# A change to a kernel

A Trainium2 kernel in raw Bass. Each change is traced through the code before it is run; then its result is given, and at the end why.

## The inputs

From the reference program:

~~~python
kernel_name = 'mk_adaln_d1_jaxref_r8_11a09c'
~~~

The reference program's inputs, by name, type and shape:

~~~text
L0_attn_x: float32 [8, 1024, 128]
L0_attn_mask: int32 [4, 256]
L0_attn_Wq: float32 [128, 128]
L0_attn_bq: float32 [128]
L0_attn_Wk: float32 [128, 128]
L0_attn_bk: float32 [128]
L0_attn_Wv: float32 [128, 128]
L0_attn_bv: float32 [128]
L0_attn_Wo: float32 [128, 128]
L0_attn_bo: float32 [128]
L0_ffn_gate_w: float32 [8, 128]
L0_ffn_lb_bias: float32 [8]
L0_ffn_expert_gate_w: float32 [8, 64, 128]
L0_ffn_expert_up_w: float32 [8, 64, 128]
L0_ffn_expert_down_w: float32 [8, 128, 64]
L0_ffn_shared_gate_w: float32 [128, 128]
L0_ffn_shared_up_w: float32 [128, 128]
L0_ffn_shared_down_w: float32 [128, 128]
L0_c: float32 [8, 128]
L0_wmod: float32 [128, 768]
~~~

## The kernel

This version passes the check below. Parts that the changes do not touch are left out, as marked.

~~~python
from contextlib import ExitStack
import concourse.bass as bass
from concourse import mybir
F32 = mybir.dt.float32
F32R = mybir.dt.float32r
BF16 = mybir.dt.bfloat16
ALU = mybir.AluOpType
ACT = mybir.ActivationFunctionType
AX_X = mybir.AxisListType.X
ts = bass.ts
P = 128
CPB = 8
HEADS, HD = 16, 8
HV = HD + 1
FV = HEADS * HV
KVW = HEADS * HD * HV
THIRDS = [(0, 6), (6, 11), (11, 16)]
UNITS = 5
MASKED_OUT = -1.0e30
LN_EPS = 1e-5
MOST = 3.0e38
ABOVE = 3.4e38
def at(b, c, lag):
    while lag > c:
        b, c = b - 1, c + CPB
    return b, c - lag, b * CPB + (c - lag)
def adaln_block(nc, x_in, wq, bq, wk, bk, wv, bv, wo, bo, gate_w, lb_bias, eg_w, eu_w, ed_w,
                sg_w, su_w, sd_w, cond, wmod, out):
    B, S, D = x_in.shape
    E, I, _ = eg_w.shape
    NCH = B * S // P
    assert D == P and S == CPB * P and E * I == (UNITS - 1) * P and D == HEADS * HD
    XCH = NCH + 2
    TILES = B * 2
    with ExitStack() as ctx:
        def sb(name, shape, dt=F32):
            return ctx.enter_context(nc.sbuf_tensor(name, shape, dt))
        def bank(name):
            return ctx.enter_context(nc.psum_tensor(name, [P, 512], F32))
        def sem(name):
            return ctx.enter_context(nc.semaphore(name))
        x_all = sb("x_all", [P, XCH * P])
# ... lines 43 to 55 left out
        ident = sb("ident", [P, P])
# ... lines 57 to 64 left out
        def ss(name, shape, dt=F32):
            return setup.enter_context(nc.sbuf_tensor(name, shape, dt))
# ... lines 67 to 74 left out
        def sr(name, shape, dt=F32):
            return router.enter_context(nc.sbuf_tensor(name, shape, dt))
# ... lines 77 to 83 left out
        def sa(name, shape, dt=F32):
            return attention.enter_context(nc.sbuf_tensor(name, shape, dt))
        w_qkv = sa("w_qkv", [P, 3 * P])
        w_o = sa("w_o", [P, P])
        w_o_ga = sa("w_o_ga", [P, P])
# ... lines 89 to 102 left out
        ones_b = sa("ones_b", [P, P], BF16)
# ... lines 104 to 109 left out
        gabo_parts = sa("gabo_parts", [P, B * D], BF16)
# ... lines 111 to 136 left out
        valT = sa("valT", [P, 2, P])
# ... lines 138 to 148 left out
        ps_q = bank("ps_q")
        ps_i = bank("ps_i")
# ... lines 151 to 172 left out
        def split_row(dve, part, row, rows, n, done, base):
            for k in range(3):
                src = row if k == 0 else rest
                nc.vector.tensor_copy(part(k), src[0:rows, 0:n]).then_inc(done, 1)
                dve.wait_ge(done, base + 2 * k + 1)
                if k < 2:
                    nc.vector.tensor_copy(hop[0:rows, 0:n], part(k)).then_inc(done, 1)
                    dve.wait_ge(done, base + 2 * k + 2)
                    nc.vector.tensor_tensor(rest[0:rows, 0:n], src[0:rows, 0:n], hop[0:rows, 0:n],
                                            ALU.subtract).then_inc(s["rest_done"], 1)
                    rest_count[0] += 1
                    dve.wait_ge(s["rest_done"], rest_count[0])
# ... lines 185 to 187 left out
        SH = UNITS - 1
        UPR = 2 * UNITS
        PARTS = (0, NCH - CPB, NCH)
        CHOICE_OPS = 14
        ROUTER_OPS = 2 * CHOICE_OPS + 9
        def unit(i):
            return (i, SH) if i < 2 else divmod(i - 2, SH)
        def pair_par(c):
            return ((c - 1) // 2 + 1) % 2 if c else 0
        def pair_cols(b, c):
            if isinstance(b, int):
                step_no = b * CPB + c
                return (0 if step_no + 2 < NCH else 2), (4 if step_no >= 6 else 2)
            return 0, 4
        def stat_before(pair):
            if isinstance(pair, int):
                return sum(2 if p < 4 or p > NCH // 2 else 4 for p in range(pair))
            return 4 * pair - 8
        def valid(n):
            return not isinstance(n, int) or 0 <= n < NCH
        def wait_count(eng, name, value, cap=None):
            if isinstance(value, int):
                if cap is not None:
                    value = min(value, cap)
                if value <= 0:
                    return
            eng.wait_ge(s[name], value)
        @block.sync
        def _(sp):
            def load(dst, src, done):
                sp.dma_start(dst, src).then_inc(done, 16)
            x_rows = x_in.rearrange("b (c p) d -> b p c d", p=P)
            out_rows = out.rearrange("b (t c p) d -> b t p c d", p=P, c=4)
            def x_batch(b):
                return x_all[:, ts(b, CPB * P)].rearrange("p (c d) -> p c d", d=D)
# ... lines 223 to 261 left out
        def _(pool):
            n = [0]
            def made(ins, wait=True):
                ins.then_inc(s["const_ident"], 1)
                n[0] += 1
                if wait:
                    pool.wait_ge(s["const_ident"], n[0])
            made(nc.gpsimd.memset(ident[:], 0.0))
            made(nc.gpsimd.affine_select(out=ident[:], in_=ident[:], compare_op=ALU.not_equal, fill=1.0,
                                         base=0, pattern=[[-1, P]], channel_multiplier=1))
            def norm_factors(pair, par, lo, hi):
                if isinstance(pair, int) and pair == 0:
                    pool.wait_ge(s["dve_const"], 2)
                pool.wait_ge(s["agg_done"], stat_before(pair) + hi - lo)
                wait_count(pool, "ln_done", pair)
                nc.gpsimd.tensor_tensor(ve[:, lo:hi], agg[:, par, lo:hi, 1], eps[:, lo:hi], ALU.add)\
                    .then_inc(s["ve_done"], 1)
                pool.wait_ge(s["ve_done"], pair + 1)
# ... lines 280 to 288 left out
            def step(b, c):
                _, c2, n2 = at(b, c, 2)
                if not isinstance(n2, int) or 0 <= n2 < NCH:
                    pool.wait_ge(s["elu_done"], n2 + 1)
                    pool.wait_ge(s["v_done"], n2 + 1)
                    if not isinstance(n2, int) or n2 >= 2:
                        pool.wait_ge(s["C_done"], 3 * n2 - 3)
                    k_b = qk[:, c2 % 4, P:2 * P].rearrange("p (h d o) -> p h d o", h=HEADS, o=1)
                    v_b = v_aug[:, c2 % 4].rearrange("p h (o m) -> p h o m", o=1)
                    shape = [P, HEADS, HD, HV]
                    nc.gpsimd.tensor_tensor(kv[:, c2 % 2, :].rearrange("p (h d m) -> p h d m", h=HEADS, d=HD),
                                            k_b.broadcast_to(shape), v_b.broadcast_to(shape),
                                            ALU.mult).then_inc(s["kv_done"], 1)
                if c % 2 == 1 and (not isinstance(b, int) or b * CPB + c - 1 <= NCH + 4):
                    lo, hi = pair_cols(b, c - 1)
                    norm_factors(b * 4 + c // 2 + 1, (c // 2 + 1) % 2, lo, hi)
                b3, c3, n = at(b, c, 3)
                if valid(n) and c3 < CPB - 1:
                    pool.wait_ge(s["s_read"], 7 * b3 + c3 + 1)
                    wait_count(pool, "inter_done", 7 * b3 + c3 - 1)
                    nc.gpsimd.tensor_tensor(s_bd[:, c3 % 2, :], s_full[:], head_mask[:], ALU.mult)\
                        .then_inc(s["sbd_done"], 1)
                b8, c8, u = at(b, c, 8)
                if valid(u):
                    pool.wait_ge(s["h2T_done"], u + 1)
                    if not isinstance(b8, int) or b8 > 0:
                        pool.wait_ge(h2_stored[c8 // 4], b8 * 32)
                    nc.gpsimd.tensor_tensor(lo_w[:, c8, :], h2T_w[:, c8 % 2, :], hi_w[:, c8, :].bitcast(F32),
                                            ALU.subtract).then_inc(s["h2w_free"], 1)
            norm_factors(0, 0, 0, 2)
            made(nc.gpsimd.tensor_copy(ident_b[:], ident[:]))
            made(nc.gpsimd.memset(tri[:], 1.0))
            made(nc.gpsimd.affine_select(out=tri[:], in_=tri[:], compare_op=ALU.is_ge, fill=0.0,
# ... lines 322 to 334 left out
            made(nc.gpsimd.iota(order[:], pattern=[[-1, E]], base=E, channel_multiplier=0,
                                allow_small_or_imprecise_dtypes=True))
            made(nc.gpsimd.memset(x_all[:, NCH * P:], 0.0))
            nc.gpsimd.memset(ones_f[:], 1.0).then_inc(s["const_all"], 1)
            for c in range(CPB):
# ... lines 340 to 342 left out
                    step(b, c)
            for c in range(CPB):
                step(B, c)
            for n in range(2):
                pool.wait_ge(s["hi_done"], n + 1)
                nc.gpsimd.tensor_tensor(hid_lo[:, n, :], hid[:, n, :], hid_hi[:, n, :].bitcast(F32),
                                        ALU.subtract).then_inc(s["lo_done"], 1)
        @block.tensor
        def _(pe):
            mm = nc.tensor.matmul
            pe.wait_ge(c_loaded, 32)
            pe.wait_ge(s["const_ident"], 2)
            nc.tensor.transpose(ps_t[:, 0:B], cond_sb[:], ident[0:B, 0:B]).then_inc(s["setup_pe"], 1)
            pe.wait_ge(s["setup_dve"], 3)
            for k in (0, 1, 3, 4, 5):
                last = mm(ps_a[:, k * B:(k + 1) * B], wmod_sb[:, ts(k, D)], condT[:, 2, :], start=True, stop=True)
            last.then_inc(s["setup_pe"], 1)
            last = mm(ps_q[0:B, 0:D], condT[:, 2, :], wmod_sb[:, ts(2, D)], start=True, stop=True)
            last.then_inc(s["setup_pe"], 1)
            pe.wait_ge(s["setup_act"], 3)
            pe.wait_ge(w_loaded, 128)
            pe.wait_ge(s["dve_const"], 1)
            pe.wait_ge(s["setup_dve"], 10)
            def step(b, c):
                _, c1, r = at(b, c, 1)
                if valid(r):
                    pe.wait_ge(s["hT_done"], r + 1)
                    wait_count(pe, "elu_done", r)
                    wait_count(pe, "v_done", r)
                    mm(ps_a[:, 0:3 * P], ones_b[:], bias_parts[:], start=True, stop=False)
                    mm(ps_a[:, 0:3 * P], hT[:, c1 % 2, :], w_qkv[:], start=False, stop=True)\
                        .then_inc(s["qkv_done"], 1)
                _, c3, q = at(b, c, 3)
                _, c5, v = at(b, c, 5)
                if valid(q):
                    pe.wait_ge(s["elu_done"], q + 1)
                if valid(q) or valid(v):
                    wait_count(pe, "qT_done", q, NCH)
                    wait_count(pe, "valT_done", v)
                if valid(q):
                    nc.tensor.transpose(ps_q[:, 0:P], qk[:, c3 % 4, 0:P], ident[:]).then_inc(s["qT_ps"], 1)
                if valid(v):
                    pe.wait_ge(s["norm_done"], v + 1)
                    nc.tensor.transpose(ps_q[:, P:2 * P], val[:, c5 % 2, :], ident[:]).then_inc(s["valT_ps"], 1)
                _, c0, a = at(b, c, 0)
                _, c8, u = at(b, c, 8)
                if valid(u):
                    pe.wait_ge(s["xn2_done"], u + 1)
                    wait_count(pe, "hT_done", a, NCH)
                    wait_count(pe, "logits_done", u)
                    nc.tensor.transpose(ps_t[:, 128:256], xn2[:, c8 % 2, :], ident[:]).then_inc(s["xn2T_ps"], 1)
                b3, c3, n = at(b, c, 3)
                if valid(n):
                    pe.wait_ge(s["kv_done"], n + 1)
                    for k, (h0, h1) in enumerate(THIRDS):
                        wait_count(pe, "qm_done", 3 * n - 2 + k)
                        w = HD * HV
                        mm(ps_c[k][:, 0:(h1 - h0) * w], tri[:], kv[:, c3 % 2, h0 * w:h1 * w],
                           start=True, stop=True).then_inc(s["C_done"], 1)
                    if c3 < CPB - 1:
                        wait_count(pe, "s_read", 7 * b3 + c3)
                        mm(ps_s[:, 0:FV], qk[:, c3 % 4, P:2 * P], v_aug[:, c3 % 4].rearrange("p h m -> p (h m)"),
                           start=(c3 == 0), stop=True, skip_group_check=True).then_inc(s["ktv_done"], 1)
                if valid(a):
                    pe.wait_ge(s["xn_done"], a + 1)
                    wait_count(pe, "hT_done", a)
                wait_count(pe, "logits_done", u)
                if valid(u):
                    pe.wait_ge(s["h2T_done"], u + 1)
                if valid(a):
                    nc.tensor.transpose(ps_t[:, 0:P], xn[:, c0 % 2, :], ident[:]).then_inc(s["xnT_done"], 1)
                if valid(u):
                    mm(ps_t[:, 256:256 + E], h2T_w[:, c8 % 2, :], rwT[:], start=True, stop=True)\
                        .then_inc(s["logits_ps"], 1)
                b5, c5, m = at(b, c, 5)
                if valid(m) or valid(n):
                    wait_count(pe, "x1_done", m)
                    wait_count(pe, "add_done", 7 * b3 + max(c3 - 1, 0), 7 * B)
                if valid(m):
                    pe.wait_ge(s["valT_done"], m + 1)
                    pe.wait_ge(s["woga_done"], b5 + 1)
                    mm(ps_i[:, 256:384], ones_b[:], gabo_parts[:, ts(b5, D)], start=True, stop=False)
                    mm(ps_i[:, 256:384], valT[:, c5 % 2, :], w_o_ga[:], start=False, stop=True)\
                        .then_inc(s["y_done"], 1)
                if valid(n) and c3 > 0:
                    pe.wait_ge(s["qT_done"], n + 1)
                    pe.wait_ge(s["sbd_done"], 7 * b3 + c3)
                    mm(ps_i[:, 0:FV], qT[:, c3 % 2, :], s_bd[:, (c3 - 1) % 2, :],
                       start=True, stop=True).then_inc(s["inter_done"], 1)
            step(0, 0)
            pe.wait_ge(w2_loaded, 128)
            nc.tensor.transpose(ps_i[:, 384:384 + E], raw_r[:], ident[0:E, 0:E])
            for bank_, shared, raw in ((ps_c[0], 0, raw_g), (ps_c[1], 1, raw_u), (ps_c[2], 2, raw_d)):
                for u in range(UNITS):
                    src = raw[:, u, :] if raw is not raw_d else raw_d[:, ts(u, P)]
                    dst = bank_[:, ts(u, P)] if u < UNITS - 1 else ps_i[:, ts(shared, P)]
                    last = nc.tensor.transpose(dst, src, ident[:])
            last.then_inc(s["setup_pe"], 1)
            step(0, 1)
            pe.wait_ge(s["const_all"], 1)
            pe.wait_ge(s["setup_dve"], 14)
            for half, bank_ in enumerate((ps_q, ps_s)):
                for b in range(4):
                    last = mm(bank_[:, ts(b, D)], spread[:, 4 * half + b, :], g8[:], start=True, stop=True)
            last.then_inc(s["setup_pe"], 1)
            step(0, 2)
            pe.wait_ge(s["setup_act"], 5)
            pe.wait_ge(s["setup_dve"], 16)
            for c in range(3, CPB):
                if c == 5:
                    pe.wait_ge(gabo_moved, 48)
                step(0, c)
            with pe.Fori(1, B) as b:
                for c in range(CPB):
                    step(b, c)
            for c in range(CPB):
                step(B, c)
            pe.wait_ge(s["qm_done"], 3 * NCH)
            pe.wait_ge(s["x1_done"], NCH)
            pe.wait_ge(s["add_done"], 7 * B)
            pe.wait_ge(s["s_read"], 7 * B)
            pe.wait_ge(s["logits_done"], NCH)
            for h in range(2):
                pe.wait_ge(h2_stored[h], 32 * (B - 1))
            def three(out_ps, w_hi, w_lo, x_hi, x_lo, start, stop):
                mm(out_ps, w_hi, x_hi, start=start, stop=False, skip_group_check=True)
                mm(out_ps, w_lo, x_hi, start=False, stop=False, skip_group_check=True)
                return mm(out_ps, w_hi, x_lo, start=False, stop=stop, skip_group_check=True)
            def gate_up(n, i, b):
                t, u = unit(i)
                j = i % 2
                tile = b * 2 + t
                x_hi = h2_hi[:, bass.ds(tile * 512, 512)]
                x_lo = h2_lo[:, bass.ds(tile * 512, 512)]
                wait_count(pe, "silu_done", n - 1)
                last = three(ps_g[j % 2][:], gw_hi[:, u, :], gw_lo[:, u, :], x_hi, x_lo, True, u == UNITS - 1)
                if u < UNITS - 1:
                    pe.wait_ge(s["selT_done"], tile + 1)
                    last = mm(ps_g[j % 2][:], pick[:, u].rearrange("e a i -> e (a i)"), selT[:, t, :],
                              start=False, stop=True, skip_group_check=True)
                last.then_inc(s["g_done"], 1)
                wait_count(pe, "hid_done", n - 1)
                three(ps_u[j % 2][:], uw_hi[:, u, :], uw_lo[:, u, :], x_hi, x_lo, True, True)\
                    .then_inc(s["u_done"], 1)
            def down(n, u, out_no, ob, j, first, last_):
                if isinstance(n, int) and n == 0:
                    pe.wait_ge(s["dwlo_done"], 1)
                pe.wait_ge(s["hi_done"], n + 1)
                if first:
                    wait_count(pe, "osb_done", out_no - 1)
                mm(ps_o[ob][:], dw_hi[:, u, :], hid_hi[:, j % 2, :], start=first, stop=False, skip_group_check=True)
                mm(ps_o[ob][:], dw_lo[:, u, :], hid_hi[:, j % 2, :], start=False, stop=False, skip_group_check=True)
                pe.wait_ge(s["lo_done"], n + 1)
                mm(ps_o[ob][:], dw_hi[:, u, :], hid_lo[:, j % 2, :], start=False, stop=last_,
                   skip_group_check=True).then_inc(s["down_done"], 1)
            def back(out_no, ob):
                pe.wait_ge(s["osb_done"], out_no + 1)
                wait_count(pe, "fin_done", out_no)
                for j in range(4):
                    last = nc.tensor.transpose(ps_x[:, ts(j, P)], o_sb[:, ob, ts(j, P)], ident[:])
                last.then_inc(s["back_done"], 1)
            def choice(no, t):
                pe.wait_ge(s["selw_done"], no + 1)
                wait_count(pe, "selT_done", no)
                for j in range(4):
                    last = nc.tensor.transpose(ps_m[:].bitcast(BF16)[0:E, ts(j, P)], sel_w[:, t, ts(j, E)], ident_b[:])
                last.then_inc(s["selT_ps"], 1)
            choice(0, 0)
# ... lines 511 to 513 left out
            def expert_row(b, first_row, last_row):
                for i in range(UPR):
                    n = b * UPR + i
                    t, u = unit(i)
                    if first_row and i == 2:
                        pe.wait_ge(s["dwhi_done"], 1)
                        pe.wait_ge(s["dwlo_done"], 2)
                    down(n, u, b * 2 + t, t, i, u == SH, u == SH - 1)
                    if i < UPR - 2:
                        gate_up(n + 2, i + 2, b)
                    elif not last_row:
                        gate_up(n + 2, i + 2 - UPR, b + 1)
                    if first_row and i == 1:
                        pe.wait_ge(s["router"], ROUTER_OPS)
                        mm(ps_m[:, 0:2 * E], ones_f[:], tot[:], start=True, stop=True).then_inc(s["tot_ps"], 1)
                    if i == 0 and not first_row:
                        back(b * 2 - 1, 1)
                    if i == 6:
                        back(b * 2, 0)
                    if u == 2 and not last_row:
                        choice(b * 2 + 2 + t, t)
            expert_row(0, True, False)
            for h in range(2):
                pe.wait_ge(h2_stored[h], 32 * B)
            with pe.Fori(1, B - 1) as b:
                expert_row(b, False, False)
            expert_row(B - 1, False, True)
            back(TILES - 1, 1)
        @block.scalar
        def _(act):
            A = nc.scalar.activation
# ... lines 545 to 547 left out
            act.wait_ge(s["setup_pe"], 2)
            A(modT[:, 0:2, :].rearrange("p k b -> p (k b)"), ps_a[:, 0:2 * B], ACT.Copy)
            A(modT[:, 3:6, :].rearrange("p k b -> p (k b)"), ps_a[:, 3 * B:6 * B], ACT.Copy)\
                .then_inc(s["setup_act"], 1)
            act.wait_ge(s["setup_pe"], 3)
            A(g_raw[:], ps_q[0:B, 0:D], ACT.Copy).then_inc(s["setup_act"], 1)
            act.wait_ge(s["setup_dve"], 4)
            def xn1(b, c):
                a_b, a_c, a = b, c, b * CPB + c
                if c == CPB:
                    a_b, a_c, a = b + 1, 0, (b + 1) * CPB
                if isinstance(a, int) and a >= NCH:
                    return
                pair = b * 4 + c // 2
                act.wait_ge(s["ln_done"], pair + 1)
                wait_count(act, "xnT_done", a - 1)
                par, col = (c // 2) % 2, c % 2
                A(xn[:, a_c % 2, :], x_all[:, ts(a, P)], ACT.Identity, bias=nmr[:, par, col:col + 1],
                  scale=rstd[:, par, col:col + 1]).then_inc(s["xn_done"], 1)
            def second_norm(b, c):
                _, c7, w = at(b, c, 7)
                if not valid(w):
                    return
                j = c7 % 2
                pair = b * 4 + (c - 1) // 2 + 1 if c else b * 4
                act.wait_ge(s["ln_done"], pair + 1)
                wait_count(act, "xn2T_ps", w - 1)
                par = pair_par(c)
                A(xn2[:, j, :], x_all[:, ts(w, P)], ACT.Identity, bias=nmr[:, par, 2 + j:3 + j],
                  scale=rstd[:, par, 2 + j:3 + j]).then_inc(s["xn2_done"], 1)
            def step(b, c):
                _, c1, r = at(b, c, 1)
                if valid(r):
                    act.wait_ge(s["qkv_done"], r + 1)
                    bk_, ck_, _ = at(b, c, 5)
                    wait_count(act, "ktv_done", 7 * bk_ + min(ck_ + 1, 7))
                    wait_count(act, "kv_done", r - 3)
                    A(v_aug[:, c1 % 4, :, 0:HD], ps_a[:, 2 * P:3 * P].rearrange("p (h m) -> p h m", m=HD),
                      ACT.Copy).then_inc(s["v_done"], 1)
                    wait_count(act, "elu_done", r - 1)
                    A(e_qk[:, c1 % 2, :], ps_a[:, 0:2 * P], ACT.Exp, bias=neg1[:]).then_inc(s["exp_done"], 1)
                _, c3, q = at(b, c, 3)
                b5, c5, v = at(b, c, 5)
                if valid(v):
                    act.wait_ge(s["valT_ps"], v + 1)
                if valid(q):
                    act.wait_ge(s["qT_ps"], q + 1)
                    wait_count(act, "inter_done", 7 * b5 + c5)
                    A(qT[:, c3 % 2, :], ps_q[:, 0:P], ACT.Copy).then_inc(s["qT_done"], 1)
                if valid(v):
                    wait_count(act, "y_done", v - 1)
                    A(valT[:, c5 % 2, :], ps_q[:, P:2 * P], ACT.Copy).then_inc(s["valT_done"], 1)
                b8, c8, u = at(b, c, 8)
                if valid(u):
                    act.wait_ge(s["xn2T_ps"], u + 1)
                    if c8 == 0:
                        A(mod2[:], modT[:, 3:5, bass.ds(b8, 1)].rearrange("p k o -> p (k o)"), ACT.Copy)\
                            .then_inc(s["mod2_done"], 1)
                        act.wait_ge(s["mod2_done"], b8 + 1)
                    if not isinstance(b8, int) or b8 > 0:
                        act.wait_ge(h2_stored[c8 // 4], b8 * 32)
                    act.wait_ge(s["h2w_free"], u + 1)
                    A(h2T_w[:, c8 % 2, :], ps_t[:, 128:256], ACT.Identity, bias=mod2[:, 0:1], scale=mod2[:, 1:2])
                    A(hi_w[:, c8, :], ps_t[:, 128:256], ACT.Identity, bias=mod2[:, 0:1],
                      scale=mod2[:, 1:2]).then_inc(s["h2T_done"], 1)
                b3, c3, n = at(b, c, 3)
                if valid(n) and c3 < CPB - 1:
                    act.wait_ge(s["ktv_done"], 7 * b3 + c3 + 1)
                    wait_count(act, "sbd_done", 7 * b3 + c3)
                    A(s_full[:], ps_s[:, 0:FV], ACT.Copy).then_inc(s["s_read"], 1)
                _, c0, a = at(b, c, 0)
                if valid(a) and c == 0:
                    A(mod1[:], modT[:, 0:2, bass.ds(b, 1)].rearrange("p k o -> p (k o)"), ACT.Copy)\
                        .then_inc(s["mod1_done"], 1)
                    act.wait_ge(s["mod1_done"], b + 1)
                if not valid(a):
                    second_norm(b, c)
                if valid(u):
                    act.wait_ge(s["logits_ps"], u + 1)
                if valid(a):
                    act.wait_ge(s["xnT_done"], a + 1)
                    wait_count(act, "qkv_done", a - 1)
                    A(hT[:, c0 % 2, :], ps_t[:, 0:P], ACT.Identity, bias=mod1[:, 0:1],
                      scale=mod1[:, 1:2]).then_inc(s["hT_done"], 1)
                if valid(u):
                    A(logits[:, ts(u, E)], ps_t[:, 256:256 + E], ACT.Copy).then_inc(s["logits_done"], 1)
                xn1(b, c + 1)
                if valid(a):
                    second_norm(b, c)
            xn1(0, 0)
            step(0, 0)
            act.wait_ge(s["setup_pe"], 4)
            for hi, bank_, k in ((gw_hi, ps_c[0], 0), (uw_hi, ps_c[1], 1)):
                A(hi[:, 0:UNITS - 1, :].rearrange("p u d -> p (u d)"), bank_[:], ACT.Copy)
                A(hi[:, UNITS - 1, :], ps_i[:, ts(k, P)], ACT.Copy)
            A(dw[:, UNITS - 1, :], ps_i[:, 2 * P:3 * P], ACT.Copy)
            A(dw_hi[:, UNITS - 1, :], ps_i[:, 2 * P:3 * P], ACT.Copy)
            A(rwT[:], ps_i[:, 384:384 + E], ACT.Copy).then_inc(s["setup_act"], 1)
            step(0, 1)
            A(dw[:, 0:UNITS - 1, :].rearrange("p u d -> p (u d)"), ps_c[2][:], ACT.Copy)
            act.wait_ge(s["setup_pe"], 5)
            A(ga_bc[:, 0:512], ps_q[:], ACT.Copy)
            A(ga_bc[:, 512:1024], ps_s[:], ACT.Copy).then_inc(s["setup_act"], 1)
            for c in range(2, CPB):
                step(0, c)
            with act.Fori(1, B) as b:
                for c in range(CPB):
                    step(b, c)
            def exp_of(part):
                act.wait_ge(s["router"], part * CHOICE_OPS + 1)
                cols = slice(PARTS[part] * E, PARTS[part + 1] * E)
                A(gl[1][:, cols], gl[0][:, cols], ACT.Exp, scale=-1.0).then_inc(s["logits_exp"], 1)
            for c in range(CPB):
                step(B, c)
                if c == 1:
                    exp_of(0)
            exp_of(1)
            A(gb_row[:], gbT[:, 0:1], ACT.Copy).then_inc(s["gbrow_done"], 1)
            def silu(n, j):
                act.wait_ge(s["g_done"], n + 1)
                wait_count(act, "hid_done", n - 1)
                A(silu_g[:, j % 2, :], ps_g[j % 2][:], ACT.Silu).then_inc(s["silu_done"], 1)
            def hidden_hi(n, j):
                act.wait_ge(s["hid_done"], n + 1)
                wait_count(act, "down_done", n - 1)
                A(hid_hi[:, j % 2, :], hid[:, j % 2, :], ACT.Copy).then_inc(s["hi_done"], 1)
            def out(out_no, ob, downs, gb):
                act.wait_ge(s["down_done"], downs)
                wait_count(act, "back_done", out_no if ob == 1 else out_no - 1)
                A(o_sb[:, ob, :], ps_o[ob][:], ACT.Identity, scale=gb)\
                    .then_inc(s["osb_done"], 1)
            def choice(no, t, reads):
                act.wait_ge(s["selT_ps"], no + 1)
                wait_count(act, "g_done", reads)
                A(selT[:, t, :], ps_m[0:E, 0:256].bitcast(BF16), ACT.Copy).then_inc(s["selT_done"], 1)
            choice(0, 0, 0)
            silu(0, 0)
            choice(1, 1, 0)
            silu(1, 1)
            def expert_row(b, first_row, last_row):
                for i in range(UPR):
                    n = b * UPR + i
                    t, u = unit(i)
                    if i == 1 and not first_row:
                        act.wait_ge(s["osb_done"], b * 2)
                    if first_row and i == 2:
                        act.wait_ge(s["wm_done"], 1)
                        A(dw_hi[:, 0:SH, :], dw[:, 0:SH, :], ACT.Copy).then_inc(s["dwhi_done"], 1)
                    hidden_hi(n, i)
                    if not (first_row and i == 0) and (i < UPR - 1 or not last_row):
                        silu(n + 1, i + 1)
                    if i == 0 and not first_row:
                        out(b * 2 - 1, 1, n, gb_row[:])
                    if i == 1 and not first_row:
                        A(gb_row[:], gbT[:, bass.ds(b, 1)], ACT.Copy).then_inc(s["gbrow_done"], 1)
                    if i == 6:
                        act.wait_ge(s["gbrow_done"], b + 1)
                        out(b * 2, 0, n, gb_row[:])
                    if u == 3 and not last_row:
                        choice(b * 2 + 2 + t, t, n + 1)
            expert_row(0, True, False)
            with act.Fori(1, B - 1) as b:
                expert_row(b, False, False)
            expert_row(B - 1, False, True)
            out(TILES - 1, 1, UPR * B, gb_row[:])
        @block.vector
        def _(dve):
            V = nc.vector
            V.memset(neg1[:], -1.0)
            V.memset(ones_b[:], 1.0)
            V.memset(v_aug[:], 1.0)
            V.memset(bias_parts[:], 0.0)
            V.memset(gabo_parts[:], 0.0).then_inc(s["dve_const"], 1)
            V.memset(minus_1[:], -1.0).then_inc(s["h2w_free"], 2)
            V.memset(eps[:], LN_EPS)
            V.memset(half_m[:], -0.5).then_inc(s["dve_const"], 1)
            def statistics(cols, chunks):
                for col, chunk in zip(cols, chunks):
                    V.bn_stats(st[:, col, :], x_all[:, chunk]).then_inc(s["stat_done"], 1)
            def mean_var(par, lo, hi):
                for col in range(lo, hi):
                    V.bn_aggr(agg[:, par, col, :], st[:, col, :]).then_inc(s["agg_done"], 1)
            def step(b, c):
                is_reg = not isinstance(b, int)
                no = b * CPB + c
                _, c1, r = at(b, c, 1)
                b3, c3, n = at(b, c, 3)
                b4, c4, v = at(b, c, 4)
                b5, c5, m = at(b, c, 5)
                if valid(r):
                    dve.wait_ge(s["exp_done"], r + 1)
                    wait_count(dve, "kv_done", r - 3)
                    wait_count(dve, "ktv_done", 7 * b5 + min(c5 + 1, 7))
                    wait_count(dve, "qT_ps", r - 3)
                    V.scalar_tensor_tensor(out=qk[:, c1 % 4, :], in0=e_qk[:, c1 % 2, :], scalar=1.0,
                                           in1=ps_a[:, 0:2 * P], op0=ALU.min, op1=ALU.max).then_inc(s["elu_done"], 1)
                def times_q(k):
                    if valid(n):
                        h0, h1 = THIRDS[k]
                        rows = (h1 - h0) * HD
                        dve.wait_ge(s["C_done"], 3 * n + k + 1)
                        V.tensor_tensor(prod[:, h0 * HD * HV:h1 * HD * HV].rearrange("p (r m) -> p r m", m=HV),
                                        ps_c[k][:, 0:rows * HV].rearrange("p (r m) -> p r m", m=HV),
                                        qk[:, c3 % 4, h0 * HD:h1 * HD].rearrange("p (r o) -> p r o", o=1)
                                        .broadcast_to([P, rows, HV]), ALU.mult).then_inc(s["qm_done"], 1)
                num = (nd if c4 > 0 else red)[:].rearrange("p (h m) -> p h m", m=HV)
                wait_count(dve, "red_done", min(n, NCH) if isinstance(n, int) else n)
                times_q(0)
                if valid(v):
                    wait_count(dve, "add_done", 7 * b4 + c4)
                    wait_count(dve, "rec_done", v)
                    V.tensor_scalar(den[:], num[:, :, HD], 1e-6, None, ALU.add).then_inc(s["den_done"], 1)
                times_q(1)
                if valid(v):
                    dve.wait_ge(s["den_done"], v + 1)
                    wait_count(dve, "norm_done", v)
                    V.reciprocal(rec[:], den[:]).then_inc(s["rec_done"], 1)
                times_q(2)
                if valid(v):
                    dve.wait_ge(s["rec_done"], v + 1)
                    wait_count(dve, "valT_ps", v - 1)
                    V.tensor_tensor(val[:, c4 % 2, :].rearrange("p (h m) -> p h m", m=HD), num[:, :, 0:HD],
                                    rec[:].rearrange("p (h o) -> p h o", o=1).broadcast_to([P, HEADS, HD]),
                                    ALU.mult).then_inc(s["norm_done"], 1)
                def attention_out():
                    if not valid(m):
                        return
                    dve.wait_ge(s["y_done"], m + 1)
                    if valid(n) and c3 > 0:
                        dve.wait_ge(s["inter_done"], 7 * b3 + c3)
                    V.tensor_tensor(x_all[:, ts(m, P)], ps_i[:, 256:384], x_all[:, ts(m, P)], ALU.add)\
                        .then_inc(s["x1_done"], 1)
                    if c5 == CPB - 1 and (is_reg or b < B):
                        V.tensor_tensor(w_o_ga[:], w_o[:], ga_bc[:, ts(b, D)], ALU.mult).then_inc(s["woga_done"], 1)
                def sum_over_d():
                    if not valid(n):
                        return
                    dve.wait_ge(s["qm_done"], 3 * n + 3)
                    if c4 == 0:
                        wait_count(dve, "norm_done", n)
                    V.tensor_reduce(red[:].rearrange("p (h m) -> p h m", m=HV),
                                    prod[:].rearrange("p (h d m) -> p h m d", d=HD, m=HV), AX_X, ALU.add)\
                        .then_inc(s["red_done"], 1)
                pairs = c % 2 == 0 and (is_reg or no <= NCH + 4)
                sum_over_d()
                attention_out()
                if pairs:
                    lo, hi = pair_cols(b, c)
                    pair = b * 4 + c // 2 + 1
                    dve.wait_ge(s["agg_done"], stat_before(pair))
                    if lo == 0:
                        statistics((0, 1), (ts(no + 2, P), ts(no + 3, P)))
                    if hi == 4:
                        dve.wait_ge(s["x1_done"], no - 4)
                        statistics((2, 3), (bass.ds(no * P - 6 * P, P), bass.ds(no * P - 5 * P, P)))
                    dve.wait_ge(s["stat_done"], stat_before(pair) + hi - lo)
                    wait_count(dve, "ln_done", pair - 1)
                if valid(n) and c3 > 0:
                    dve.wait_ge(s["red_done"], n + 1)
                    dve.wait_ge(s["inter_done"], 7 * b3 + c3)
                    V.tensor_tensor(nd[:], ps_i[:, 0:FV], red[:], ALU.add).then_inc(s["add_done"], 1)
                if pairs:
                    mean_var((c // 2 + 1) % 2, lo, hi)
            dve.wait_ge(x_loaded[0], 16)
            statistics((0, 1), (ts(0, P), ts(1, P)))
            dve.wait_ge(s["stat_done"], 2)
            mean_var(0, 0, 2)
            dve.wait_ge(s["setup_act"], 1)
            V.tensor_scalar(condT[:, 0, :], condT[:, 0, :], 1.0, None, ALU.add).then_inc(s["setup_dve"], 1)
            dve.wait_ge(s["setup_dve"], 1)
            V.reciprocal(condT[:, 1, :], condT[:, 0, :]).then_inc(s["setup_dve"], 1)
            dve.wait_ge(s["setup_dve"], 2)
            V.tensor_tensor(condT[:, 2, :], ps_t[:, 0:B], condT[:, 1, :], ALU.mult).then_inc(s["setup_dve"], 1)
            dve.wait_ge(s["setup_act"], 2)
            V.tensor_scalar(modT[:, 1, :], modT[:, 1, :], 1.0, None, ALU.add)
            V.tensor_scalar(modT[:, 4, :], modT[:, 4, :], 1.0, None, ALU.add)\
                .then_inc(s["setup_dve"], 1)
            dve.wait_ge(w_loaded, 128)
            V.tensor_scalar(bias_row[0:1, 0:2 * P], bias_row[0:1, 0:2 * P], 1.0, None, ALU.add)\
                .then_inc(s["setup_dve"], 1)
            dve.wait_ge(s["setup_dve"], 5)
            split_row(dve, lambda k: bias_parts[32 * k:32 * k + 1, 0:3 * P], bias_row, 1, 3 * P, s["setup_dve"], 5)
            for c in range(CPB):
                if c == 1:
                    dve.wait_ge(s["setup_act"], 3)
                    V.tensor_scalar(g_sgn[:], g_raw[:], 0.0, 2.0, ALU.is_ge, ALU.mult)
                    V.tensor_scalar(gb_sgn[:], modT[:, 5, :], 0.0, 2.0, ALU.is_ge, ALU.mult).then_inc(s["setup_dve"], 1)
                    dve.wait_ge(s["setup_dve"], 11)
                    V.tensor_scalar(g_sgn[:], g_sgn[:], -1.0, None, ALU.add)
                    V.tensor_scalar(gb_sgn[:], gb_sgn[:], -1.0, None, ALU.add).then_inc(s["setup_dve"], 1)
                    dve.wait_ge(s["setup_dve"], 12)
                    V.tensor_tensor(g_raw[:], g_raw[:], g_sgn[:], ALU.mult)
                    V.tensor_tensor(gbT[:], modT[:, 5, :], gb_sgn[:], ALU.mult).then_inc(s["setup_dve"], 1)
                    dve.wait_ge(s["setup_dve"], 13)
                    V.scalar_tensor_tensor(out=g8[:], in0=g_raw[:], scalar=0.25, in1=g_sgn[:], op0=ALU.max,
                                           op1=ALU.mult)
                    V.scalar_tensor_tensor(out=gbT[:], in0=gbT[:], scalar=0.25, in1=gb_sgn[:], op0=ALU.max,
                                           op1=ALU.mult).then_inc(s["setup_dve"], 1)
                if c == 2:
# ... lines 847 to 851 left out
                    for hi, lo, bank_, k in ((gw_hi, gw_lo, ps_c[0], 0), (uw_hi, uw_lo, ps_c[1], 1)):
                        V.tensor_tensor(lo[:, 0:UNITS - 1, :], bank_[:].rearrange("p (u d) -> p u d", d=P),
                                        hi[:, 0:UNITS - 1, :].bitcast(F32), ALU.subtract)
                        last = V.tensor_tensor(lo[:, UNITS - 1, :], ps_i[:, ts(k, P)],
                                               hi[:, UNITS - 1, :].bitcast(F32), ALU.subtract)
                    last.then_inc(s["setup_dve"], 1)
                if c == 3:
# ... lines 859 to 861 left out
                    dve.wait_ge(s["setup_act"], 5)
                    V.tensor_tensor(w_o_ga[:], w_o[:], ga_bc[:, 0:D], ALU.mult).then_inc(s["woga_done"], 1)
                if c == 6:
                    dve.wait_ge(x_loaded[1], 16)
# ... lines 866 to 872 left out
            def made(ins):
                ins.then_inc(s["router"], 1)
                steps[0] += 1
            def router_op(part, k):
                n0, n1 = (PARTS[part], PARTS[part + 1]) if k < CHOICE_OPS else (0, NCH)
                size = [P, n1 - n0, E]
                def g(i):
                    return gl[i][:, n0 * E:n1 * E].rearrange("p (n e) -> p n e", e=E)
                def m(i):
                    return gm[:, i, n0:n1]
                def over_e(i):
                    return m(i).rearrange("p (n o) -> p n o", o=1).broadcast_to(size)
                order_b = order[:].rearrange("p (o e) -> p o e", o=1).broadcast_to(size)
                sel = sel_m1[:, n0 * E:n1 * E]
                if k == 0:
                    dve.wait_ge(s["logits_done"], n1)
                    made(V.tensor_tensor(g(0), logits[:, n0 * E:n1 * E].rearrange("p (n e) -> p n e", e=E),
                                         lb_bc[:].rearrange("p (o e) -> p o e", o=1).broadcast_to(size), ALU.add))
                    return
                dve.wait_ge(s["router"], steps[0])
                if k == 1:
                    dve.wait_ge(s["logits_exp"], part + 1)
                    made(V.tensor_scalar(g(0), g(1), 1.0, MOST, ALU.add, ALU.min))
                if k in (2, 8):
                    made(V.tensor_reduce(m(k // 8), g(0), AX_X, ALU.min))
# ... lines 898 to 901 left out
                if k in (5, 11):
                    made(V.tensor_reduce(m(2 + k // 8), g(4), AX_X, ALU.max))
                if k in (6, 12):
                    made(V.tensor_tensor(g(2 + k // 8), g(4), over_e(2 + k // 8), ALU.is_equal))
                if k == 7:
                    made(V.scalar_tensor_tensor(out=g(0), in0=g(2), scalar=ABOVE, in1=g(0), op0=ALU.mult,
                                                op1=ALU.add))
                if k == 13:
                    made(V.scalar_tensor_tensor(out=sel.rearrange("p (n e) -> p n e", e=E), in0=g(2), scalar=-1.0,
                                                in1=g(3), op0=ALU.add, op1=ALU.add))
                if k == 14:
                    made(V.reciprocal(gm[:, 0:2, n0:n1], gm[:, 0:2, n0:n1]))
                if k == 15:
                    made(V.scalar_tensor_tensor(out=m(4), in0=m(0), scalar=1e-8, in1=m(1), op0=ALU.add, op1=ALU.add))
                if k == 16:
                    made(V.reciprocal(m(5), m(4)))
# ... lines 918 to 930 left out
            UNTIL = (1, 1, 4, 7, 11, CHOICE_OPS, CHOICE_OPS, CHOICE_OPS)
            for c in range(CPB):
# ... lines 933 to 935 left out
                if c == 5:
                    dve.wait_ge(s["router"], CHOICE_OPS)
                    for q in range(2):
                        V.tensor_copy(sel_w[:, q, :], sel_m1[:, ts(q, 4 * E)]).then_inc(s["selw_done"], 1)
            assert steps[0] == CHOICE_OPS
            def hidden(n, j):
                dve.wait_ge(s["silu_done"], n + 1)
                dve.wait_ge(s["u_done"], n + 1)
                wait_count(dve, "lo_done", n - 1)
                V.tensor_tensor(hid[:, j % 2, :], silu_g[:, j % 2, :], ps_u[j % 2][:], ALU.mult)\
                    .then_inc(s["hid_done"], 1)
            def finish(tile):
                dve.wait_ge(s["back_done"], tile + 1)
                xs = x_all[:, bass.ds(tile * 512, 512)]
                V.tensor_tensor(xs, xs, ps_x[:], ALU.add).then_inc(s["fin_done"], 1)
            def hidden_lo(n, j):
                dve.wait_ge(s["hi_done"], n + 1)
                wait_count(dve, "down_done", n - 1)
                wait_count(dve, "lo_done", n)
                V.tensor_tensor(hid_lo[:, j % 2, :], hid[:, j % 2, :], hid_hi[:, j % 2, :].bitcast(F32),
                                ALU.subtract).then_inc(s["lo_done"], 1)
# ... lines 957 to 1002 left out
_INS = ['L0_attn_x', 'L0_attn_Wq', 'L0_attn_bq', 'L0_attn_Wk', 'L0_attn_bk', 'L0_attn_Wv', 'L0_attn_bv',
# ... lines 1004 to 1006 left out
_OUTS = [((8, 1024, 128), 'float32')]
def kernel(**inputs):
# ... lines 1009 to 1014 left out
    for name in _INS:
        a = _np.ascontiguousarray(inputs[name])
        arrays[f"in_{name}_dram"] = a
        args.append(nc.dram_tensor(f"in_{name}_dram", a.shape, _mybir.dt.from_np(a.dtype), kind="ExternalInput").ap())
    for i, (shape, dtype) in enumerate(_OUTS):
        dt = _mybir.dt.from_np(_np.dtype(dtype))
        args.append(nc.dram_tensor(f"out_{i}_dram", shape, dt, kind="ExternalOutput").ap())
# ... lines 1022 to 1026 left out
~~~

## The check

Each version is built for the chip and then run in the instruction-level simulator with its race detector on. The run must end, and the outputs must be finite and agree with the reference within bounds. A version can fail by a data race, a semaphore race, a deadlock, NaN or inf, wrong values, a read of memory that it has not written, or a refusal by the build. The simulator fills memory that was never written with NaN and refuses most reads of bytes that still belong to an earlier tile.

## Change 1, to the kernel above

~~~diff
--- before.py
+++ after.py
@@ -422,7 +422,8 @@
                     pe.wait_ge(s["valT_done"], m + 1)
                     pe.wait_ge(s["woga_done"], b5 + 1)
                     mm(ps_i[:, 256:384], ones_b[:], gabo_parts[:, ts(b5, D)], start=True, stop=False)
-                    mm(ps_i[:, 256:384], valT[:, c5 % 2, :], w_o_ga[:], start=False, stop=True)\
+                    mm(ps_i[:, 256:384], valT[:, c5 % 2, :], w_o_ga[:], start=False, stop=False)
+                    mm(ps_i[:, 256:384], ident[:], x_all[:, ts(m, P)], start=False, stop=True)\
                         .then_inc(s["y_done"], 1)
                 if valid(n) and c3 > 0:
                     pe.wait_ge(s["qT_done"], n + 1)
@@ -632,6 +633,11 @@
                 if valid(u):
                     A(logits[:, ts(u, E)], ps_t[:, 256:256 + E], ACT.Copy).then_inc(s["logits_done"], 1)
                 xn1(b, c + 1)
+                if valid(v):
+                    act.wait_ge(s["y_done"], v + 1)
+                    if valid(n) and c3 > 0:
+                        act.wait_ge(s["inter_done"], 7 * b3 + c3)
+                    A(x_all[:, ts(v, P)], ps_i[:, 256:384], ACT.Copy).then_inc(s["x1_done"], 1)
                 if valid(a):
                     second_norm(b, c)
             xn1(0, 0)
@@ -769,15 +775,9 @@
                     V.tensor_tensor(val[:, c4 % 2, :].rearrange("p (h m) -> p h m", m=HD), num[:, :, 0:HD],
                                     rec[:].rearrange("p (h o) -> p h o", o=1).broadcast_to([P, HEADS, HD]),
                                     ALU.mult).then_inc(s["norm_done"], 1)
-                def attention_out():
-                    if not valid(m):
-                        return
-                    dve.wait_ge(s["y_done"], m + 1)
-                    if valid(n) and c3 > 0:
-                        dve.wait_ge(s["inter_done"], 7 * b3 + c3)
-                    V.tensor_tensor(x_all[:, ts(m, P)], ps_i[:, 256:384], x_all[:, ts(m, P)], ALU.add)\
-                        .then_inc(s["x1_done"], 1)
-                    if c5 == CPB - 1 and (is_reg or b < B):
+                def next_w_o_ga():
+                    if valid(m) and c5 == CPB - 1 and (is_reg or b < B):
+                        dve.wait_ge(s["y_done"], m + 1)
                         V.tensor_tensor(w_o_ga[:], w_o[:], ga_bc[:, ts(b, D)], ALU.mult).then_inc(s["woga_done"], 1)
                 def sum_over_d():
                     if not valid(n):
@@ -790,7 +790,7 @@
                         .then_inc(s["red_done"], 1)
                 pairs = c % 2 == 0 and (is_reg or no <= NCH + 4)
                 sum_over_d()
-                attention_out()
+                next_w_o_ga()
                 if pairs:
                     lo, hi = pair_cols(b, c)
                     pair = b * 4 + c // 2 + 1
~~~

### Trace

1. The diff, in order.
 - PE step: the second `ps_i[:, 256:384]` matmul gets `stop=False`. A third, `ident[:]` by `x_all[:, ts(m, P)]`, closes the group and carries `y_done`.
 - ACT step: after `xn1(b, c + 1)` it waits for `y_done` and, where `valid(n) and c3 > 0`, for `inter_done`. It then copies `ps_i[:, 256:384]` to `x_all[:, ts(v, P)]` and increments `x1_done`.
 - DVE step: `attention_out` goes, with its two waits, its add and its `x1_done`. `next_w_o_ga` keeps a `y_done` wait and the `w_o_ga` write.
 - DVE call site: renamed.

2. Operands of the new matmul. `ident` is [128,128] F32 in SBUF and complete at `const_ident` 2, which PE waits for at its start. `x_all` is F32 with a 128-column slice. The output is 128 fp32 columns (bytes 1024 to 1536 of the bank), inside one 2 KiB bank. Contraction is over the 128 tokens of the partition dim, so `ident.T @ x` is x itself with layout [token, d], matching `valT.T @ w_o_ga`. The group is start=True, then two without start. The value is bias + attention + x, as before, and the ACT copy adds nothing twice. Values close, up to rounding order.

3. Who writes `x_all[:, ts(m)]` before PE reads it? The chunk comes from a DMA. DVE waits for `x_loaded[0]`, takes statistics, Pool makes `ln_done`, ACT makes `xn`, and the chain goes on to `valT_done` at m + 1, for which PE waits. For chunk 0 that is PE step 5. For batch 1 DVE waits for `x_loaded[1]` at c == 6 before the statistics; the waits for later batches are in left-out lines. The chunk was not yet updated, because its `x1_done` follows `y_done`. Closed.

4. Does ACT overwrite the chunk while PE or another engine reads it? ACT waits for `y_done` v + 1, which is on the last matmul; the Trainium skill's tensor-engine page states that matmuls complete in program order. DVE's `bn_stats` of the raw chunk precedes `ln_done`, which precedes `xn`. ACT's own read by `xn1` fed `xnT_done`. No open reader.

5. Readers after the write. `statistics((2, 3), ...)` at even c waits for `x1_done` no - 4. At no = 6 that is 2, and chunks 0 and 1 are read. The increments come from ACT at steps 5 and 6, so the count means the same. `second_norm` at no = 7 reads chunk 0 after `ln_done`, which follows those statistics. Closed.

6. Does moving `x1_done` to ACT make a cycle? Step no = 6: DVE waits for `x1_done` 2, from ACT step 6. ACT there needs `y_done` 2; PE needs `x1_done` 1 (ACT step 5), `valT_done` 2 (earlier in ACT step 6), `add_done` 2 (c3 = 3, DVE step 5) and `woga_done` 1. ACT's `inter_done` 3 needs `qT_done` 4 (ACT, earlier) and `sbd_done` 3 (Pool step 5). None waits for the blocked part of DVE step 6.
 ACT's `xn1(0, 7)` before the copy needs `ln_done` 4, made by Pool at step 5 out of DVE step 4. At odd c, `xn1(b, 2)` in step (b, 1) needs `ln_done` 4b + 2, out of DVE step (b, 0), whose `x1_done` ACT gave at the end of step (b, 0). No cycle.

7. The batch edge. At c = 4, c5 = 7: DVE waits for `y_done` m + 1, then writes `w_o_ga`. PE has finished reading the old weights, and step c = 5 waits for `woga_done` b + 1. The first `w_o_ga` is made in the c == 3 setup.

8. The tail, b = B. `a` is invalid, so `second_norm(B, c)` stands before the copy. At c = 1 it needs `ln_done` 4B + 2, from DVE step (B, 0), which used the copy of ACT step (B, 0). At c = 5 it needs 4B + 4, from DVE step (B, 4), with `x1_done` NCH from ACT step (B, 4). `exp_of(0)` needs `router` 1, and op 0 needs `logits_done` 56, which ACT supplied at the end of batch B - 1. The body of `router_op` is partly left out and is not guessed at. The printed waits do not close a cycle.

9. PE writes against the ACT read in bank `ps_i`. ACT waits for `y_done`, and for `inter_done` 7 * b3 + c3, so this step's PE writes have ended. The next step's writes wait for `x1_done` m and for `add_done`. At c3 = 0 there is no inter matmul. Closed for PE.

10. Who else reads bank `ps_i`? DVE: `V.tensor_tensor(nd[:], ps_i[:, 0:FV], red[:], ALU.add)`, after `red_done` n + 1 and `inter_done` 7 * b3 + c3. Before the change both reads of `ps_i` stood on the DVE queue. Now columns 256:384 are read by ACT and 0:144 by DVE, on all partitions of one bank. Is there a wait between them?
 Step no = 7 (c = 7, m = 2, n = 4, c3 = 4): ACT waits for `y_done` 3 and `inter_done` 4. DVE waits for `red_done` 5 and `inter_done` 4. `pairs` is false, so DVE has no `x1_done` wait. ACT has no `add_done` wait. Neither read is ordered before the other, and both are released by the same inter matmul.
 At even c with hi == 4 (no = 6) DVE's `x1_done` 2 precedes the `nd` add, so these are ordered. No such wait exists at no = 5, at 7 or at the odd steps of the loop.

11. Does that matter, both being reads of disjoint columns? The Trainium skill's PSUM page counts a ScalarE read with a VectorE read of one bank × quadrant as a collision, disjoint columns included, with mostly wrong data. The bytes themselves do not conflict, so a detector that looks only at writes would stay silent; the printed lines do not settle that.

12. Weighing. Values, deadlock, initialisation and the write hazards on `x_all`, `w_o_ga` and PE's writes close. The open place is the unordered ACT and DVE access to bank `ps_i` at odd steps, first at step 5 (c3 = 2). The forecast is a PSUM bank conflict between the new ACT copy and the `nd` add, with real doubt as to whether a read-against-read pair is reported.

Verdict before the run: it fails with a data race (chance of passing: 42 in 100).

### Result

The version failed with a data race.

~~~text
PsumBankConflict: PSUM bank conflict (core 0): DVE READ(ps_i) and the earlier Activation READ(ps_i) both use PSUM bank 3, partitions 0-31, and nothing orders them: the earlier instruction is Activation instruction #46 and engine DVE is only synchronized with Activation instructions through #42.
Prior Instruction I-2159 : ACT Activation wait:S[inter_done]>=2 out=[dt.float32@x_all_set:[[8448, 128], [1, 128]]] in=[dt.float32@ps_i_set+256:[[512, 128], [1, 128]], 0, 1, 0] func=ActivationFunctionType.Copy  update:S[x1_done]++1
Current Instruction I-3284 : DVE TensorTensor wait:S[inter_done]>=2 out=[dt.float32@nd_set:[[144, 128], [1, 144]]] in=[dt.float32@ps_i_set:[[512, 128], [1, 144]], dt.float32@red_set:[[144, 128], [1, 144]]] op=AluOpType.add  update:S[add_done]++1
  Fi
~~~

## Trying a fix

Step 10 found this. The message is its step no = 5: `inter_done` 2 releases ACT's copy of `ps_i_set+256` and DVE's `nd` add. DVE knows Activation only through #42; the copy is #46. DVE must wait for `x1_done` m + 1 before that add.

~~~diff
--- before.py
+++ after.py
@@ -806,4 +806,5 @@
                     dve.wait_ge(s["red_done"], n + 1)
                     dve.wait_ge(s["inter_done"], 7 * b3 + c3)
+                    wait_count(dve, "x1_done", m + 1)
                     V.tensor_tensor(nd[:], ps_i[:, 0:FV], red[:], ALU.add).then_inc(s["add_done"], 1)
                 if pairs:
~~~

The wait orders each `nd` add after the same step's ACT copy. The next copy follows the add through PE's `add_done` wait and `y_done`. The main risk is a cycle, but ACT's copy needs only `ln_done`, `norm_done` and `add_done` from earlier DVE steps, and even steps already wait for the same count, no - 4. Negative m is skipped by `wait_count`. Left-out lines or a second hidden conflict remain a modest doubt. Chance of passing: 87 in 100.

The patched version passed the check.

The patched version passed; it was not run on a chip. The wait cures the fault by ordering each `nd` add behind the copy it could meet. It gives up the overlap of the two reads at odd steps. The forecast's "needs only" is false: PE also waits for `elu_done`, `qm_done` and `woga_done`, all from earlier DVE steps. The pass shows no cycle. The reverse order, through `add_done` and `y_done`, was already there.

## Why change 1 failed

Two engines may not access one PSUM bank and quadrant at the same time, reads and disjoint columns included; the rule comes from the message and the Trainium skill's PSUM page. In the passing kernel `attention_out` and the `nd` add were both DVE instructions, on one in-order queue. On a chip, by that page, overlapping reads raise an error and mostly return wrong data; no version here was run on a chip.

The trace in hindsight. The forecast was right. Steps 10 and 11 decided it and hold: step 10 found the unordered pair, and step 11 gave the rule. The result settles step 11's doubt: the detector does report a read against a read in disjoint columns. Step 3's claim for batches after the first two rests partly on left-out lines, since only `x_loaded[1]` at c == 6 is printed, and step 8 leaves `router_op` open. The failing run stopped at kernel step no = 5 and could not test what trace steps 6 to 8 say of later kernel steps. The patched version ran to the end with one more wait, so the waits argued there close no cycle, and the values agree within bounds.

To carry over. When a PSUM read moves from one engine to another, list every access that another engine makes to that bank and quadrant, reads and disjoint columns included, and look for a chain of waits that orders each pair, at odd and even steps alike. A wait for the same matmul in front of two reads does not order them against each other.
